# A change to a kernel

A Trainium2 kernel in raw Bass. Each change is traced through the code before it is run; then its result is given, and at the end why.

## The inputs

From the reference program:

~~~python
kernel_name = 'mk_dlrm_tower_d1_rec_r8_e28dc5'
~~~

The reference program's inputs, by name, type and shape:

~~~text
dense_ctx: float32 [512, 16]
ids: int32 [512, 39]
tbl_0: float32 [125000, 16]
tbl_1: float32 [12500, 16]
tbl_2: float32 [125000, 16]
tbl_3: float32 [125000, 16]
tbl_4: float32 [1250, 16]
tbl_5: float32 [125000, 16]
tbl_6: float32 [125000, 16]
tbl_7: float32 [12500, 16]
tbl_8: float32 [1250, 16]
tbl_9: float32 [125000, 16]
tbl_10: float32 [1000, 16]
tbl_11: float32 [1250, 16]
tbl_12: float32 [1250, 16]
tbl_13: float32 [1250, 16]
tbl_14: float32 [12500, 16]
tbl_15: float32 [12500, 16]
tbl_16: float32 [12500, 16]
tbl_17: float32 [1250, 16]
tbl_18: float32 [1000, 16]
tbl_19: float32 [12500, 16]
tbl_20: float32 [1000, 16]
tbl_21: float32 [1250, 16]
tbl_22: float32 [125000, 16]
tbl_23: float32 [125000, 16]
tbl_24: float32 [1000, 16]
tbl_25: float32 [1000, 16]
tbl_26: float32 [1000, 16]
tbl_27: float32 [12500, 16]
tbl_28: float32 [1000, 16]
tbl_29: float32 [12500, 16]
tbl_30: float32 [1250, 16]
tbl_31: float32 [1000, 16]
tbl_32: float32 [125000, 16]
tbl_33: float32 [1000, 16]
tbl_34: float32 [1250, 16]
tbl_35: float32 [12500, 16]
tbl_36: float32 [125000, 16]
tbl_37: float32 [1250, 16]
tbl_38: float32 [1000, 16]
W_top1: float32 [400, 512]
b_top1: float32 [512]
W_top2: float32 [512, 256]
b_top2: float32 [256]
W_top3: float32 [256, 1]
L0_rec_W0: float32 [128, 1521]
L0_rec_b0: float32 [128]
L0_rec_W1: float32 [128, 4992]
L0_rec_b1: float32 [128]
L0_rec_W2: float32 [128, 4992]
L0_rec_b2: float32 [128]
~~~

## The kernel

This version passes the check below. Parts that the changes do not touch are left out, as marked.

~~~python
from contextlib import ExitStack
import numpy as np
import concourse.bass as bass
from concourse import mybir
F32 = mybir.dt.float32
F32R = mybir.dt.float32r
BF16 = mybir.dt.bfloat16
I32 = mybir.dt.int32
ALU = mybir.AluOpType
ACT = mybir.ActivationFunctionType
AX = mybir.AxisListType
BATCH, FIELDS, DIM, HID = 512, 39, 16, 128
P = 128
TILE = 512
ROWS = TILE // DIM
STEPS = BATCH // ROWS
BLOCKS = BATCH // P
PER_BLOCK = STEPS // BLOCKS
G_COLUMNS = FIELDS + 1
PARTS = 3
STACK = PARTS * FIELDS
L0_TILES = 7
J_GROUP, K_GROUP = 8, 16
A_GROUPS = -(-FIELDS // J_GROUP)
B_GROUPS = HID // K_GROUP
PAIRS = A_GROUPS * B_GROUPS // 2
A_PAIRS = B_GROUPS // 2
RING, RING_LOW = 5, 4
SUB = TILE // P
SUB_ROWS = P // DIM
QUART = DIM // 4
TOP1, TOP2 = 512, 256
L2_ROWS = P
LOW_LAG = 3
DMA_INC = 16
CONSTANTS = 8
SEL0, SELA = L0_TILES * P, A_GROUPS * P
SEL_COLUMNS = SEL0 + SELA + FIELDS
LAST = L0_TILES - 1
LAST_ROWS = 32
MEMBERS = L0_TILES * FIELDS
SQUARES = L0_TILES - 2
EARLY_FIELDS = 33
POOL_DOUBLES = [9, 12, 12, 12] + 2 * [12, 9, 12, 12] + [13, 13, 13, 13]
GATHERS = [0, 10, 10, 10, 9, 18, 7, 7, 7] + 7 * [0]
POOL_START = 6
CLOCK_BEFORE_TURNS, CLOCK_BEFORE_SUMS, CLOCK_BEFORE_STEPS = 18, 3, 20
TURNS = {1: [(14, 0)], 2: [(2, 1), (7, 2), (12, 3)]}
TURN_LAG = 4
SPLIT_STEP, SPLIT_AT = 1, 9
def takers(step):
    first = POOL_START if step == 0 else 0
    n, of = POOL_DOUBLES[step], PAIRS - first
    return ["dve"] * first + ["pool" if (i + 1) * n // of > i * n // of else "dve" for i in range(of)]
def build(nc, ids, tables, dense, w0a, w0b, w1, w2, wt1, wt2, wt3, bias, bt1, bt2, selections, members, mask, eye, out):
    ctx = ExitStack()
    with ctx:
        def sb(name, shape, dt=F32):
            return ctx.enter_context(nc.sbuf_tensor(name, shape, dt))
        def sem(name):
            return ctx.enter_context(nc.semaphore(name))
        idx = sb("idx", [P, BLOCKS, FIELDS], I32)
        emb = sb("emb", [P, 2, FIELDS * DIM])
        parts = sb("parts", [STACK, 2 * P * DIM], BF16)
        w1_high = sb("w1_high", [P, A_GROUPS * B_GROUPS, HID], F32R)
        w1_low = sb("w1_low", [P, A_GROUPS * B_GROUPS, HID], F32R)
        w0_high = sb("w0_high", [P, L0_TILES, HID], F32R)
        w0_low = sb("w0_low", [P, L0_TILES, HID], F32R)
        w2_sb = sb("w2_sb", [P, FIELDS, HID])
        Z = sb("Z", [P, RING, 2 * TILE])
# ... lines 71 to 73 left out
        z0_high = sb("z0_high", [P, 2, TILE], F32R)
        z0_low = sb("z0_low", [P, 2, TILE], F32R)
# ... lines 76 to 80 left out
        G = sb("G", [P, G_COLUMNS, L2_ROWS])
        res = sb("res", [P, 3, BATCH])
        split_sb = sb("split_sb", [P, DIM * STACK], BF16)
# ... lines 84 to 95 left out
        wt3_sb = sb("wt3_sb", [P, TOP2 // P])
        z0 = [x2T[:].rearrange("p a b -> p (a b)"), z0_odd[:, 0:TILE]]
        w1_stage = Z[:].rearrange("p r c -> p (r c)")[:, 0:A_GROUPS * B_GROUPS * HID]
        setup_flat = G[:].rearrange("p j b -> p (j b)")
        sel_stage = setup_flat[0:STACK, 0:SEL_COLUMNS]
        members_sb = setup_flat[:, SEL_COLUMNS:SEL_COLUMNS + MEMBERS].rearrange("p (t f) -> p t f", f=FIELDS)
        sel_end = SEL_COLUMNS + MEMBERS
        w0_stage, w0b_stage = (setup_flat[:, sel_end + n * L0_TILES * HID:sel_end + (n + 1) * L0_TILES * HID]
                               for n in range(2))
        top_flat = x1_rep[:].rearrange("p b c -> p (b c)")
        wt1_sb = top_flat[:, 0:2 * TOP1].rearrange("p (c n) -> p c n", c=2)
        wt2_sb = top_flat[:, 2 * TOP1:2 * TOP1 + TOP1 // P * TOP2].rearrange("p (c n) -> p c n", c=TOP1 // P)
        wt1_early = emb[:].rearrange("p a b -> p (a b)")[:, 0:2 * TOP1].rearrange("p (c n) -> p c n", c=2)
        dense_sb = split_sb[:].bitcast(F32)[0:DIM, 0:BATCH]
        h_flat = Z[:].rearrange("p r c -> p (r c)")
        h1 = h_flat[:, 0:TOP1 // P * BATCH].rearrange("p (c n) -> p c n", c=TOP1 // P)
        y_sb = h_flat[0:1, (TOP1 + TOP2) // P * BATCH:((TOP1 + TOP2) // P + 1) * BATCH]
        h2 = h_flat[:, TOP1 // P * BATCH:(TOP1 + TOP2) // P * BATCH].rearrange("p (c n) -> p c n", c=TOP2 // P)
        bank = [ctx.enter_context(nc.psum_tensor(f"bank{i}", [P, TILE], F32)) for i in range(8)]
        bank_a, bank_s, bank_x1, bank_x2, bank_r2 = bank[0:2], bank[2:4], bank[4], [bank[5], bank[7]], bank[6]
        bank_h1, bank_l2 = [bank_x1, bank_x2[0], bank_r2, bank_a[0]], bank_a[1]
        idx_in, w1_in, w0_in, w0b_in, w2_in = (sem(n) for n in ("idx_in", "w1_in", "w0_in", "w0b_in", "w2_in"))
        const_in, early_in, top_in, y_out = (sem(n) for n in ("const_in", "early_in", "top_in", "y_out"))
        gathered0_early = sem("gathered0_early")
        gathered = [sem("gathered0"), sem("gathered1")] + [sem("gathered_later")] * (BLOCKS - 2)
        w1_high_ready, w1_low_ready, w0_summed, w0_ready, w0_high_ready, w0_low_ready, bias_ready, sel_ready = (
            sem(n) for n in ("w1_high_ready", "w1_low_ready", "w0_summed", "w0_ready", "w0_high_ready",
                             "w0_low_ready", "bias_ready", "sel_ready"))
        taken_off = sem("taken_off")
        high_ready = sem("high_ready")
        rest_ready = sem("rest_ready")
        mid_ready = sem("mid_ready")
        low_ready = sem("low_ready")
        eye_ready = sem("eye_ready")
        turned = sem("turned")
# ... lines 131 to 136 left out
        l0_done = sem("l0_done")
# ... lines 138 to 144 left out
        z_low_pool = sem("z_low_pool")
        used = sem("used")
        x2_ready = sem("x2_ready")
        x2_pooled = sem("x2_pooled")
        x0_turned = sem("x0_turned")
        x2_turned = sem("x2_turned")
        diag_ready = sem("diag_ready")
        x2T_ready = sem("x2T_ready")
        g_done = sem("g_done")
        g_ready = sem("g_ready")
        l2_done = sem("l2_done")
        res2_ready = sem("res2_ready")
        h1_done, h1_ready, h2_done, h2_ready, y_done, y_ready = (
            sem(n) for n in ("h1_done", "h1_ready", "h2_done", "h2_ready", "y_done", "y_ready"))
        def wait(eng, semaphore, value):
            if not isinstance(value, int) or value > 0:
                eng.wait_ge(semaphore, value)
        def part_wait(eng):
            eng.wait_ge(const_in, CONSTANTS * DMA_INC)
        def taker(blk, q, i):
            return takers(PER_BLOCK * (blk if isinstance(blk, int) else 1) + q)[i]
        def low_count(who, blk, q, i):
            if not isinstance(blk, int):
                per_block = low_count(who, 2, 0, -1) - low_count(who, 1, 0, -1)
                return (blk - 1) * per_block + low_count_in(who, 1, q, i)
            return low_count_in(who, blk, q, i)
        def low_count_in(who, blk, q, i):
            n = 0
            for step in range(PER_BLOCK * blk + q + 1):
                kinds = takers(step)
                n += sum(k == who for k in (kinds if step < PER_BLOCK * blk + q else kinds[:i + 1]))
            return n
        def before(blk, q, i, back):
            i -= back
            if i < 0:
                i, q = i + PAIRS, q - 1
            if q < 0:
                if isinstance(blk, int) and blk == 0:
                    return None
                q += PER_BLOCK
                blk = blk - 1
            return blk, q, i
        def wait_low(eng, blk, q, i):
            who = taker(blk, q, i)
            eng.wait_ge(z_low_pool if who == "pool" else z_low_dve, low_count(who, blk, q, i))
        def splits(blk):
            return blk + 2
        def is_last(blk):
            return isinstance(blk, int) and blk == BLOCKS - 1
        def turns(blk, q):
            return [] if is_last(blk) else [(at, m, 4 * (blk + 1) + m) for at, m in TURNS.get(q, [])]
        def has_next(blk, q):
            return not (isinstance(blk, int) and PER_BLOCK * blk + q == STEPS - 1)
        def is_step(blk, q, n):
            return isinstance(blk, int) and PER_BLOCK * blk + q == n
        def parity(blk):
            return blk % 2 if isinstance(blk, int) else blk * (-1) + 2
        def tile_columns(blk, q, at=0, size=TILE):
            half = parity(blk)
            if q < 0 or q >= PER_BLOCK:
                half = (1 - half) if isinstance(blk, int) else blk - 1
            return parts[:, bass.ds(half * (P * DIM) + (q % PER_BLOCK) * TILE + at, size)]
        def next_block_columns(blk, quarter):
            half = (1 - parity(blk)) if isinstance(blk, int) else blk - 1
            cols = parts[:, bass.ds(half * (P * DIM), P * DIM)].rearrange("p (b d) -> p b d", d=DIM)
            return cols[:, :, QUART * quarter:QUART * (quarter + 1)]
        def rows_by_dim(rows):
            return rows.rearrange("p (f d) -> p d f", d=DIM)
        def rows_after(blk):
            return emb[:].rearrange("p a b -> p (a b)")[:, bass.ds((blk - 1) * (FIELDS * DIM), FIELDS * DIM)]
# ... lines 215 to 218 left out
        def _(sp):
            sp.dma_start(idx[:], ids).then_inc(idx_in, DMA_INC)
            for dst, src in ((eye_sb[:], eye), (sel_stage, selections),
                             (setup_flat[:, SEL_COLUMNS:sel_end], members), (mask_sb[:], mask),
                             (bias_sb[:, 0:3], bias), (bt1_sb[:], bt1), (bt2_sb[:], bt2), (wt3_sb[:], wt3)):
                sp.dma_start(dst, src).then_inc(const_in, DMA_INC)
            sp.dma_start(w1_stage, w1).then_inc(w1_in, DMA_INC)
            sp.dma_start(w0_stage, w0a).then_inc(w0_in, DMA_INC)
            sp.dma_start(w0b_stage, w0b).then_inc(w0b_in, DMA_INC)
            sp.dma_start(w2_sb[:], w2).then_inc(w2_in, DMA_INC)
            def spread_x1(t):
                if isinstance(t, int) and t == 0:
                    sp.wait_ge(x1_ready, 1)
                for pair in range(A_PAIRS):
                    wait(sp, z_ready, PAIRS * (t - 1) + PAIRS - A_PAIRS + pair + 1 if has_tile_before(t) else 0)
                    for b in (2 * pair, 2 * pair + 1):
                        rows = x1[K_GROUP * b:K_GROUP * (b + 1), :]
                        sp.dma_start(x1_rep[:, b, :], rows.unsqueeze(1).to_broadcast([K_GROUP, J_GROUP, TILE])
                                     ).then_inc(x1_spread[pair], DMA_INC)
            def has_tile_before(t):
                return not (isinstance(t, int) and t == 0)
            def steps(blk):
                for q in range(PER_BLOCK):
                    if has_next(blk, q):
                        spread_x1(PER_BLOCK * blk + q + 1)
            spread_x1(0)
            steps(0)
            with sp.Fori(1, BLOCKS - 1) as blk:
                steps(blk)
            sp.wait_ge(parts_ready, 4 * BLOCKS)
            sp.dma_start(wt1_early[:, 0], wt1[0:P, :]).then_inc(early_in, DMA_INC)
            sp.dma_start(wt1_early[0:DIM, 1], wt1[3 * P:3 * P + DIM, :]).then_inc(early_in, DMA_INC)
            sp.dma_start(dense_sb, dense).then_inc(early_in, DMA_INC)
            steps(BLOCKS - 1)
            sp.wait_ge(z_ready, PAIRS * STEPS)
            sp.dma_start(wt1_sb, wt1[P:3 * P, :].rearrange("(c p) n -> p c n", p=P)).then_inc(top_in, DMA_INC)
            sp.dma_start(wt2_sb, wt2.rearrange("(c p) n -> p c n", p=P)).then_inc(top_in, DMA_INC)
            sp.wait_ge(y_ready, 1)
            sp.dma_start(out.rearrange("b o -> o b"), y_sb).then_inc(y_out, DMA_INC)
            sp.wait_ge(y_out, DMA_INC)
        @block.gpsimd
        def _(pool):
            def gather(blk, f):
                pool.indirect_dma_start(emb[:, blk % 2, f * DIM:(f + 1) * DIM], None, tables[f],
                                        bass.IndirectOffsetOnAxis(ap=idx[:, blk, f:f + 1], axis=0)
                                        ).then_inc(gathered0_early if blk == 0 and f < EARLY_FIELDS else gathered[blk],
                                                   DMA_INC)
            def gather_next():
                blk, f = todo.pop(0)
                if f == 0:
                    pool.wait_ge(rest_ready, splits(blk - 2))
                    wait(pool, gathered[blk], (blk - 2) * FIELDS * DMA_INC)
                gather(blk, f)
            pool.wait_ge(idx_in, DMA_INC)
            for b in range(2):
                for f in range(FIELDS):
                    gather(b, f)
            todo = [(b, f) for b in range(2, BLOCKS) for f in range(FIELDS)]
            for step in range(STEPS):
                blk, q = divmod(step, PER_BLOCK)
                for i in range(PAIRS):
                    if taker(blk, q, i) == "pool":
                        pool.wait_ge(z_high_ready, PAIRS * step + i + 1)
                        wait(pool, used, PAIRS * step + i + 1 - RING_LOW)
                        pool.tensor_tensor(Z_low[:, i % RING_LOW, :], Z[:, i % RING, :],
                                           Z_high[:, i % RING, :].bitcast(F32), ALU.subtract).then_inc(z_low_pool, 1)
                    n = GATHERS[step]
                    if (i + 1) * n // PAIRS > i * n // PAIRS:
                        gather_next()
        @block.scalar
        def _(act):
            def copy(dst, src):
                return nc.scalar.copy(dst, src)
            def keep_quarter(blk, m, number, src):
                part_wait(act)
                act.wait_ge(turned, number + 1)
                if m == 0 and not (isinstance(blk, int) and blk <= 0):
                    act.wait_ge(x0_turned, PER_BLOCK * blk)
                copy(next_block_columns(blk, m), src[0:STACK, :].rearrange("p (d b) -> p b d", d=QUART)
                     ).then_inc(parts_ready, 1)
            def square(t, k, rest_read=None):
                z = z0[k % 2]
                if k == 0:
                    wait(act, g_done, SUB * (t - 2))
                if k == 1 and rest_read is not None:
                    act.wait_ge(low_ready, rest_read)
                act.wait_ge(l0_spread, L0_TILES * t + k + 1)
                wait(act, z0_low_ready, L0_TILES * t + max(k - 1, 0))
                nc.scalar.activation(z, bank_s[k % 2][:], ACT.Square).then_inc(z0_ready, 1)
            def square_high(t, k):
                act.wait_ge(z0_ready, L0_TILES * t + k + 1)
                if k < 2:
                    wait(act, l0_done, L0_TILES * t)
                else:
                    act.wait_ge(l0_high_done, LAST * t + k - 1)
                copy(z0_high[:, k % 2, :], z0[k % 2]).then_inc(z0_high_ready, 1)
            def evacuate_x1(t):
                act.wait_ge(l0_done, L0_TILES * (t + 1))
                wait(act, x1_pooled, t)
                nc.scalar.activation(x1[:], bank_x1[:], ACT.Identity, bias=bias_sb[:, 0:1]).then_inc(x1_ready, 1)
            def diagonal(n):
                act.wait_ge(x0_turned, n)
                wait(act, g_done, SUB * (n - 1))
                x0_cols = bank_s[0][:, 0:SUB * FIELDS].rearrange("p (s j) -> p s j", j=FIELDS)
                for b in range(SUB_ROWS):
                    last = nc.scalar.activation(x0_diag[:, :, b, 0:FIELDS], x0_cols, ACT.Copy, scale=mask_sb[:, b:b + 1])
                last.then_inc(diag_ready, 1)
            def evacuate_x2(n, q):
                act.wait_ge(used, PAIRS * n)
                wait(act, x2_turned, n - 1)
                nc.scalar.activation(x2[:], bank_x2[q % 2][:], ACT.Identity,
                                     bias=bias_sb[:, 1:2]).then_inc(x2_ready, 1)
            def evacuate_x2T(n, squares_done):
                act.wait_ge(x2_turned, n)
                wait(act, g_done, SUB * (n - 1))
                wait(act, z0_low_ready, squares_done)
                copy(x2T[:].rearrange("p a b -> p (a b)"), bank_s[1][:]).then_inc(x2T_ready, 1)
            def evacuate_g(n, tile, sub, blocks_done):
                act.wait_ge(g_done, SUB * (n - 1) + sub + 1)
                if tile == 0 and sub == 0:
                    wait(act, l2_done, blocks_done)
                    wait(act, x2_pooled, blocks_done)
                at = ROWS * tile + SUB_ROWS * sub
                copy(G[:, :, at:at + SUB_ROWS].rearrange("p j b -> p b j"),
                     bank_s[sub % 2][:, 0:SUB_ROWS * G_COLUMNS].rearrange("p (b j) -> p b j", j=G_COLUMNS)
                     ).then_inc(g_ready, 1)
            def keep_pooled_x2(number):
                part_wait(act)
                act.wait_ge(g_ready, PER_BLOCK * SUB * (number + 1))
                copy(res[:, 1, bass.ds(number * P, P)], G[:, FIELDS, :]).then_inc(x2_pooled, 1)
            def evacuate_res2(number, src=bank_r2):
                part_wait(act)
                act.wait_ge(l2_done, number + 1)
                nc.scalar.activation(res[:, 2, bass.ds(number * L2_ROWS, L2_ROWS)], src[:, 0:L2_ROWS], ACT.Identity,
                                     bias=bias_sb[:, 3:4]).then_inc(res2_ready, 1)
            act.wait_ge(const_in, CONSTANTS * DMA_INC)
            nc.scalar.mul(bias_sb[:, 3:4], bias_sb[:, 2:3], float(DIM)).then_inc(bias_ready, 1)
            copy(sel_sb[:], sel_stage).then_inc(sel_ready, 1)
            copy(x0_diag[:, :, :, FIELDS], mask_sb[:].unsqueeze(1).to_broadcast([P, SUB, SUB_ROWS]))
# ... lines 358 to 374 left out
            def steps(blk, next_rows=None, next_gathered=None, next_count=None):
                for q in range(PER_BLOCK):
                    n = PER_BLOCK * blk + q
                    t = n + 1
                    todo = turns(blk, q)
                    for i in range(PAIRS):
                        if i == 4 and not is_step(blk, q, 0):
                            evacuate_x2(n, q - 1)
                        for k in range(L0_TILES):
                            if i == 4 + k and has_next(blk, q):
                                square(t, k, splits(blk) + 1 if q == SPLIT_STEP + 1 and not is_last(blk) else None)
                        if i == 13 and has_next(blk, q):
                            evacuate_x1(t)
                        if q == SPLIT_STEP and not is_last(blk):
                            if i == SPLIT_AT:
                                part_wait(act)
                                act.wait_ge(next_gathered, next_count)
                                wait(act, turned, 4 * (blk + 1))
                                copy(split[:, :, 0, :], rows_by_dim(next_rows)).then_inc(high_ready, 1)
                            if i == SPLIT_AT + 4:
                                act.wait_ge(rest_ready, splits(blk) + 1)
                                copy(split[:, :, 1, :], rest).then_inc(mid_ready, 1)
                        for at, m, number in todo:
                            if i == at + TURN_LAG:
                                keep_quarter(blk, m, number, bank_x2[(q - 1) % 2])
                        if not is_step(blk, q, 0):
                            if i == 13:
                                diagonal(n)
                                evacuate_x2T(n, L0_TILES * (t + 1 if has_next(blk, q) else STEPS))
                            if q == 1 and not is_step(blk, q, 1):
                                if i == 14:
                                    keep_pooled_x2(blk - 1)
                                if i == 16:
                                    evacuate_res2(blk - 1)
                            if i >= 16:
                                evacuate_g(n, (q - 1) % PER_BLOCK, i - 16, blk)
                        act.wait_ge(z_ready, PAIRS * n + i + 1)
                        wait(act, used, PAIRS * n + i + 1 - RING)
                        copy(Z_high[:, i % RING, :], Z[:, i % RING, :]).then_inc(z_high_ready, 1)
                        for k in range(L0_TILES):
                            if i == 4 + k and has_next(blk, q):
                                square_high(t, k)
# ... lines 417 to 428 left out
            for m in range(TOP1 // P):
                act.wait_ge(h1_done, m + 1)
                nc.scalar.activation(h1[:, m, :], bank_h1[m][:], ACT.Relu, bias=bt1_sb[:, m:m + 1]).then_inc(h1_ready, 1)
            for m in range(TOP2 // P):
                act.wait_ge(h2_done, m + 1)
                nc.scalar.activation(h2[:, m, :], bank_s[m][:], ACT.Relu, bias=bt2_sb[:, m:m + 1]).then_inc(h2_ready, 1)
            act.wait_ge(y_done, 1)
            copy(y_sb, bank_l2[0:1, :]).then_inc(y_ready, 1)
        @block.vector
        def _(dve):
            def l0_low(t, k):
                dve.wait_ge(z0_high_ready, L0_TILES * t + k + 1)
                if k < LAST:
                    wait(dve, l0_done, L0_TILES * t + max(k - 1, 0))
                    nc.vector.tensor_tensor(z0_low[:, k % 2, :], z0[k % 2], z0_high[:, k % 2, :].bitcast(F32),
                                            ALU.subtract).then_inc(z0_low_ready, 1)
                else:
                    third = slice(2 * LAST_ROWS, 3 * LAST_ROWS)
                    high = z0_high[third, k % 2, :]
                    nc.vector.tensor_tensor(high, z0[k % 2][third, :], high.bitcast(F32),
                                            ALU.subtract).then_inc(z0_low_ready, 1)
            def pool_x1(t):
                part_wait(dve)
                dve.wait_ge(x1_ready, t + 1)
                nc.vector.reduce_sum(res[:, 0, bass.ds(t * ROWS, ROWS)],
                                     x1[:].rearrange("p (b d) -> p b d", d=DIM), AX.X).then_inc(x1_pooled, 1)
            def low_part(at):
                blk, q, i = at
                n = PER_BLOCK * blk + q
                dve.wait_ge(z_high_ready, PAIRS * n + i + 1)
                wait(dve, used, PAIRS * n + i + 1 - RING_LOW)
                nc.vector.tensor_tensor(Z_low[:, i % RING_LOW, :], Z[:, i % RING, :], Z_high[:, i % RING, :].bitcast(F32),
                                        ALU.subtract).then_inc(z_low_dve, 1)
            dve.wait_ge(w0_in, DMA_INC)
            dve.wait_ge(w0b_in, DMA_INC)
            nc.vector.tensor_tensor(w0_stage, w0_stage, w0b_stage, ALU.add).then_inc(w0_summed, 1)
            dve.wait_ge(w0_summed, 1)
            nc.vector.tensor_scalar(w0_stage, w0_stage, 0.5, None, ALU.mult).then_inc(w0_summed, 1)
            dve.wait_ge(taken_off, 1)
            squares = w0_stage[0:FIELDS, SQUARES * HID:(SQUARES + 1) * HID]
            nc.vector.tensor_tensor(squares, squares, bank_x1[0:FIELDS, 0:HID], ALU.subtract).then_inc(w0_ready, 1)
            dve.wait_ge(w0_high_ready, 1)
            nc.vector.tensor_tensor(w0_low[:].rearrange("p t h -> p (t h)"), w0_stage,
                                    w0_high[:].rearrange("p t h -> p (t h)").bitcast(F32), ALU.subtract).then_inc(w0_low_ready, 1)
            dve.wait_ge(w0_low_ready, 1)
            second = slice(LAST_ROWS, 2 * LAST_ROWS)
            nc.vector.tensor_copy(w0_high[second, LAST, :], w0_low[second, LAST, :].bitcast(F32)).then_inc(w0_low_ready, 1)
            dve.wait_ge(w1_high_ready, 1)
            nc.vector.tensor_tensor(w1_low[:].rearrange("p t h -> p (t h)"), w1_stage,
                                    w1_high[:].rearrange("p t h -> p (t h)").bitcast(F32), ALU.subtract).then_inc(w1_low_ready, 1)
            for n, (fields, done) in enumerate(first_batches):
                dve.wait_ge(done, (fields.stop - fields.start) * DMA_INC)
                dve.wait_ge(high_ready, n + 1)
                nc.vector.tensor_tensor(rest[:, :, fields], first_rows[:, :, fields], split[:, :, 0, fields],
                                        ALU.subtract).then_inc(rest_ready, 1)
                dve.wait_ge(mid_ready, n + 1)
                nc.vector.tensor_tensor(split[:, :, 2, fields], rest[:, :, fields], split[:, :, 1, fields],
                                        ALU.subtract).then_inc(low_ready, 1)
            for m in (1, 3):
                dve.wait_ge(turned, m + 1)
                nc.vector.tensor_copy(next_block_columns(-1, m), bank[m][0:STACK, :].rearrange("p (d b) -> p b d", d=QUART)
                                      ).then_inc(parts_ready, 1)
            dve.wait_ge(const_in, CONSTANTS * DMA_INC)
            for k in range(L0_TILES):
                l0_low(0, k)
            pool_x1(0)
            def steps(blk, next_rows=None, next_gathered=None, next_count=None):
                for q in range(PER_BLOCK):
                    n = PER_BLOCK * blk + q
                    t = n + 1
                    for i in range(PAIRS):
                        if has_next(blk, q):
                            for k in range(L0_TILES):
                                if i == 6 + k:
                                    l0_low(t, k)
                            if i == 15:
                                pool_x1(t)
                        if q == SPLIT_STEP and not is_last(blk):
                            if i == SPLIT_AT + 3:
                                dve.wait_ge(next_gathered, next_count)
                                dve.wait_ge(high_ready, splits(blk) + 1)
                                dve.wait_ge(z0_low_ready, L0_TILES * t + LAST)
                                nc.vector.tensor_tensor(rest, rows_by_dim(next_rows), split[:, :, 0, :],
                                                        ALU.subtract).then_inc(rest_ready, 1)
                            if i == SPLIT_AT + 6:
                                dve.wait_ge(mid_ready, splits(blk) + 1)
                                nc.vector.tensor_tensor(split[:, :, 2, :], rest, split[:, :, 1, :],
                                                        ALU.subtract).then_inc(low_ready, 1)
                        a, b = i // A_PAIRS, 2 * (i % A_PAIRS)
                        if i % A_PAIRS == 0:
                            dve.wait_ge(a_ready, A_GROUPS * n + a + 1)
                        if i < A_PAIRS:
                            dve.wait_ge(x1_spread[i], 2 * DMA_INC * (n + 1))
                        last_user = before(blk, q, i, RING)
                        if last_user is not None:
                            wait_low(dve, *last_user)
                        nc.vector.tensor_tensor(
                            Z[:, i % RING, :].rearrange("p (u c) -> p u c", u=2),
                            bank_a[(q + a) % 2][:].unsqueeze(1).to_broadcast([P, 2, TILE]),
                            x1_rep[:, b:b + 2, :], ALU.mult).then_inc(z_ready, 1)
                        due = before(blk, q, i, LOW_LAG)
                        if due is not None and taker(*due) == "dve":
                            low_part(due)
# ... lines 532 to 539 left out
        def _(pe):
            mm = nc.tensor.matmul
            def turn_quarter(m, dst):
                for d in range(QUART):
                    last = mm(dst[0:STACK, P * d:P * (d + 1)], split[:, QUART * m + d].rearrange("p a f -> p (a f)"),
                              eye_bf[:], start=True, stop=True)
                last.then_inc(turned, 1)
            def keep_clock(count):
                for _ in range(count):
                    mm(bank_r2[:], sel_sb[:, SEL0:SEL0 + P], sel_sb[:, 0:TILE], start=True, stop=True)
            def l0_select(blk, q, k):
                mm(bank_s[k % 2][:], sel0_sb[:, k, :], tile_columns(blk, q),
                   start=True, stop=True).then_inc(l0_spread, 1)
            def l0_high(t, k):
                if k == 0:
                    wait(pe, x1_ready, t)
                pe.wait_ge(z0_high_ready, L0_TILES * t + k + 1)
                mm(bank_x1[:], w0_low[:, k, :], z0_high[:, k % 2, :], start=(k == 0), stop=False)
                mm(bank_x1[:], w0_high[:, k, :], z0_high[:, k % 2, :],
                   start=False, stop=False).then_inc(l0_high_done, 1)
            def l0_low(t, k):
                pe.wait_ge(z0_low_ready, L0_TILES * t + k + 1)
                if k < LAST:
                    mm(bank_x1[:], w0_high[:, k, :], z0_low[:, k % 2, :], start=False, stop=False).then_inc(l0_done, 1)
                else:
                    mm(bank_x1[:], w0_high[0:3 * LAST_ROWS, k, :], z0_high[0:3 * LAST_ROWS, k % 2, :],
                       start=False, stop=True).then_inc(l0_done, 1)
            def select_fields(blk, q, a):
                mm(bank_a[(q + a) % 2][:], selA_sb[:, a, :], tile_columns(blk, q),
                   start=True, stop=True).then_inc(a_ready, 1)
            def high_products(n, q, i):
                pe.wait_ge(z_high_ready, PAIRS * n + i + 1)
                for u in range(2):
                    for w in (w1_high, w1_low):
                        mm(bank_x2[q % 2][:], w[:, 2 * i + u, :], Z_high[:, i % RING, u * TILE:(u + 1) * TILE],
                           start=(i == 0 and u == 0 and w is w1_high), stop=False)
            def low_products(at):
                blk, q, i = at
                wait_low(pe, blk, q, i)
                for u in range(2):
                    last = mm(bank_x2[q % 2][:], w1_high[:, 2 * i + u, :], Z_low[:, i % RING_LOW, u * TILE:(u + 1) * TILE],
                              start=False, stop=(i == PAIRS - 1 and u == 1))
                last.then_inc(used, 1)
            def turn_x0(blk, q):
                for s in range(SUB):
                    last = mm(bank_s[0][:, s * FIELDS:(s + 1) * FIELDS], tile_columns(blk, q - 1, s * P, P),
                              selT_sb[:], start=True, stop=True)
                last.then_inc(x0_turned, 1)
            def turn_x2(n):
                pe.wait_ge(x2_ready, n)
                for s in range(SUB):
                    last = nc.tensor.transpose(bank_s[1][:, s * P:(s + 1) * P], x2[:, s * P:(s + 1) * P], eye_sb[:])
                last.then_inc(x2_turned, 1)
            def g_product(n, sub):
                if sub == 0:
                    pe.wait_ge(diag_ready, n)
                    pe.wait_ge(x2T_ready, n)
                if sub >= 2:
                    pe.wait_ge(g_ready, SUB * (n - 1) + sub - 1)
                mm(bank_s[sub % 2][:, 0:SUB_ROWS * G_COLUMNS], x2T[:, sub, :],
                   x0_diag[:, sub].rearrange("p b j -> p (b j)"), start=True, stop=True).then_inc(g_done, 1)
            def l2_product(number, j, dst=bank_r2):
                if j == 0:
                    pe.wait_ge(g_ready, PER_BLOCK * SUB * (number + 1))
                    wait(pe, res2_ready, number)
                last = mm(dst[:, 0:L2_ROWS], w2_sb[:, j, :], G[:, j, :], start=(j == 0), stop=(j == FIELDS - 1))
                if j == FIELDS - 1:
                    last.then_inc(l2_done, 1)
            pe.wait_ge(const_in, CONSTANTS * DMA_INC)
            pe.wait_ge(w0_summed, 2)
            for k in range(L0_TILES):
# ... lines 611 to 615 left out
            keep_clock(CLOCK_BEFORE_TURNS)
            pe.wait_ge(eye_ready, 1)
            pe.wait_ge(low_ready, 2)
            for m in (0, 1, 2, 3):
                turn_quarter(m, bank[m])
            keep_clock(CLOCK_BEFORE_SUMS)
            pe.wait_ge(parts_ready, 4)
            pe.wait_ge(w0_low_ready, 2)
            for k in range(L0_TILES):
                if k >= 2:
                    pe.wait_ge(z0_ready, k - 1)
                l0_select(0, 0, k)
                if k >= 1:
                    l0_high(0, k - 1)
                if k >= 2:
                    l0_low(0, k - 2)
            for k in range(LAST - 1, L0_TILES):
                l0_low(0, k)
            for a in range(2):
                select_fields(0, 0, a)
            pe.wait_ge(w1_low_ready, 1)
            pe.wait_ge(w2_in, DMA_INC)
            keep_clock(CLOCK_BEFORE_STEPS)
            def free_of_step_before(blk, q, b):
                n = PER_BLOCK * blk + q
                if is_step(blk, q, 0) or is_step(blk, q, 1):
                    pe.wait_ge(z0_ready, L0_TILES * (n + 1) - b)
                else:
                    pe.wait_ge(g_ready, SUB * (n - 1) - 1 + b)
            def steps(blk):
                for q in range(PER_BLOCK):
# ... lines 647 to 649 left out
                    for i in range(PAIRS):
# ... lines 651 to 681 left out
                                turn_x0(blk, q)
                            if i == 10:
                                if has_next(blk, q):
                                    pe.wait_ge(z0_ready, L0_TILES * t + L0_TILES - 1)
                                else:
                                    free_of_step_before(blk, q, 1)
                                turn_x2(n)
                            if 13 <= i < 13 + SUB:
                                g_product(n, i - 13)
                            if q == 1 and not is_step(blk, q, 1):
                                for j in range(3 * i, min(3 * i + 3, FIELDS)):
                                    l2_product(blk - 1, j)
                        if i % A_PAIRS == 1:
                            a = i // A_PAIRS
                            if a + 2 < A_GROUPS or has_next(blk, q):
                                pe.wait_ge(z_ready, PAIRS * n + A_PAIRS * (a + 1))
                                if a + 2 < A_GROUPS:
                                    select_fields(blk, q, a + 2)
                                else:
                                    select_fields(blk, q + 1, a + 2 - A_GROUPS)
                        if not has_next(blk, q) and i in (12, 14, 16):
                            top1_early((i - 12) // 2)
                        if i == 0:
                            wait(pe, x2_ready, n - 1)
                            if q - 1 in TURNS and not is_last(blk):
                                wait(pe, parts_ready, 4 * (blk + 1) + TURNS[q - 1][-1][1] + 1)
                        high_products(n, q, i)
                        late = before(blk, q, i, 1)
                        if late is not None:
                            low_products(late)
            def top1(m, c, weights, start=False, stop=False):
                rows = P if c < 3 else DIM
                rhs = res[:, c, :] if c < 3 else dense_sb
                return mm(bank_h1[m][:], weights[0:rows, m * P:(m + 1) * P], rhs, start=start, stop=stop)
            def top1_early(m):
                pe.wait_ge(early_in, 3 * DMA_INC)
                pe.wait_ge(x1_pooled, STEPS)
                top1(m, 0, wt1_early[:, 0], start=True)
                top1(m, 3, wt1_early[:, 1])
            steps(0)
            with pe.Fori(1, BLOCKS - 1) as blk:
                steps(blk)
            steps(BLOCKS - 1)
            free_of_step_before(BLOCKS, 0, 0)
            turn_x0(BLOCKS, 0)
            low_products((BLOCKS - 1, PER_BLOCK - 1, PAIRS - 1))
            free_of_step_before(BLOCKS, 0, 1)
            pe.wait_ge(z_ready, PAIRS * STEPS)
            top1_early(3)
            turn_x2(STEPS)
            pe.wait_ge(top_in, 2 * DMA_INC)
            for sub in range(SUB):
                g_product(STEPS, sub)
            for j in range(FIELDS):
                l2_product(BLOCKS - 1, j, bank_l2)
            pe.wait_ge(x2_pooled, BLOCKS)
            for m in range(TOP1 // P):
                top1(m, 1, wt1_sb[:, 0])
            pe.wait_ge(res2_ready, BLOCKS)
            for m in range(TOP1 // P):
                top1(m, 2, wt1_sb[:, 1], stop=True).then_inc(h1_done, 1)
            for c in range(TOP1 // P):
                pe.wait_ge(h1_ready, c + 1)
                for m in range(TOP2 // P):
                    last = mm(bank_s[m][:], wt2_sb[:, c, m * P:(m + 1) * P], h1[:, c, :], start=(c == 0), stop=(c == 3))
                    if c == TOP1 // P - 1:
                        last.then_inc(h2_done, 1)
            for c in range(TOP2 // P):
                pe.wait_ge(h2_ready, c + 1)
                last = mm(bank_l2[0:1, :], wt3_sb[:, c:c + 1], h2[:, c, :], start=(c == 0), stop=(c == 1))
            last.then_inc(y_done, 1)
def layouts(v):
    f = np.arange(FIELDS)
    w0 = v["L0_rec_W0"].reshape(HID, FIELDS, FIELDS)
    w0a = np.zeros((P, L0_TILES, HID), np.float32)
    w0b = np.zeros((P, L0_TILES, HID), np.float32)
    sel0 = np.zeros((STACK, L0_TILES, P), np.float32)
    members = np.zeros((P, L0_TILES, FIELDS), np.float32)
# ... lines 760 to 763 left out
        for at in ([row] if tile < LAST else [row, row + LAST_ROWS, row + 2 * LAST_ROWS]):
# ... lines 765 to 769 left out
        if j != g:
            members[row, tile, [j, g]] = 1
    selA = np.zeros((STACK, A_GROUPS, P), np.float32)
    for a in range(A_GROUPS):
        for p in range(P):
            j = J_GROUP * a + p % J_GROUP
            if j < FIELDS:
                selA[[j, j + FIELDS, j + 2 * FIELDS], a, p] = 1
    selT = np.tile(np.eye(FIELDS, dtype=np.float32), (PARTS, 1))
    w1 = np.zeros((HID, A_GROUPS * J_GROUP, HID), np.float32)
    w1[:, :FIELDS] = v["L0_rec_W1"].reshape(HID, FIELDS, HID)
    w1 = w1.reshape(HID, A_GROUPS, J_GROUP, B_GROUPS, K_GROUP).transpose(4, 2, 1, 3, 0).reshape(P, -1)
    return {
        "ids": v["ids"].reshape(BLOCKS, P, FIELDS).transpose(1, 0, 2),
        "dense": v["dense_ctx"].T,
        "w0a": w0a.reshape(P, -1),
        "w0b": w0b.reshape(P, -1),
        "w1": w1,
        "w2": v["L0_rec_W2"].reshape(HID, FIELDS, HID).transpose(2, 1, 0),
        "wt1": v["W_top1"],
        "wt2": v["W_top2"],
        "wt3": v["W_top3"].reshape(TOP2 // P, P).T,
        "bias": np.stack([v["L0_rec_b0"], v["L0_rec_b1"], v["L0_rec_b2"]], axis=1),
        "bt1": v["b_top1"].reshape(TOP1 // P, P).T,
        "bt2": v["b_top2"].reshape(TOP2 // P, P).T,
        "selections": np.concatenate([sel0.reshape(STACK, -1), selA.reshape(STACK, -1), selT], axis=1),
        "members": members.reshape(P, -1),
        "mask": np.repeat(np.eye(SUB_ROWS, dtype=np.float32), DIM, axis=0),
        "eye": np.eye(P, dtype=np.float32),
    }
def kernel(**inputs):
    import concourse.bacc as bacc
    from concourse.bass_utils import run_bass_kernel_spmd
# ... lines 803 to 805 left out
    def given(name, a):
        arrays[name] = np.ascontiguousarray(a)
        return nc.dram_tensor(name, a.shape, mybir.dt.from_np(a.dtype), kind="ExternalInput").ap()
    args = {k: given(f"in_{k}", a) for k, a in layouts(v).items()}
    tables = [given(f"in_tbl_{f}", v[f"tbl_{f}"]) for f in range(FIELDS)]
    out = nc.dram_tensor("out_y", (BATCH, 1), F32, kind="ExternalOutput").ap()
    build(nc, tables=tables, out=out, **args)
    return run_bass_kernel_spmd(nc, [arrays], core_ids=[0]).results[0]["out_y"]
~~~

## The check

Each version is built for the chip and then run in the instruction-level simulator with its race detector on. The run must end, and the outputs must be finite and agree with the reference within bounds. A version can fail by a data race, a semaphore race, a deadlock, NaN or inf, wrong values, a read of memory that it has not written, or a refusal by the build. The simulator fills memory that was never written with NaN and refuses most reads of bytes that still belong to an earlier tile. The race detector takes semaphore waits and drains, with what follows from them, as order. Queue order serves between TensorE's matmuls and transposes, except in the row-tile case below; on another engine it does not order a compute instruction's write after an earlier compute instruction's read, whatever the distance. It also counts as data races, when nothing orders them, two engines on one PSUM bank and 32-partition quadrant, reads included; two matmuls from different row tiles of one tiling mode into one bank and quadrant; and two Pool instructions in which different Q7 cores both read or both write the same 16 partitions, the cores being counted from each operand's start partition. A wait on an engine's compute instruction covers its earlier compute instructions. Most reads of SBUF or PSUM bytes last written under another tensor's name are refused, padding included.

## Change 1, to the kernel above

~~~diff
--- before.py
+++ after.py
@@ -25,6 +25,7 @@
 B_GROUPS = HID // K_GROUP
 PAIRS = A_GROUPS * B_GROUPS // 2
 A_PAIRS = B_GROUPS // 2
+FIELDS_AT, FIELDS_AT_FIRST = 1, 2
 RING, RING_LOW = 5, 4
 SUB = TILE // P
 SUB_ROWS = P // DIM
@@ -41,18 +42,28 @@
 MEMBERS = L0_TILES * FIELDS
 SQUARES = L0_TILES - 2
 EARLY_FIELDS = 33
-POOL_DOUBLES = [9, 12, 12, 12] + 2 * [12, 9, 12, 12] + [13, 13, 13, 13]
-GATHERS = [0, 10, 10, 10, 9, 18, 7, 7, 7] + 7 * [0]
-POOL_START = 6
-CLOCK_BEFORE_TURNS, CLOCK_BEFORE_SUMS, CLOCK_BEFORE_STEPS = 18, 3, 20
+FIRST_BLOCK = ["DDPDPDPDPDPDPDPDPDPD",
+               "DDPDPDPDPDPDPDPDPDPD",
+               "DDPDPDPDPDPDPDPDPDPD",
+               "DDPDPDPDPDPDPDPDPDPD"]
+LOOP_BLOCKS = ["DDPDPDPDPDPDPDPDPDPD",
+               "DDPDPDPDPDPDPDPDPDPD",
+               "DDPDPDPDPDPDPDPDPDPD",
+               "DDPDPDPDPDPDPDPDPDPD"]
+LAST_BLOCK = ["DDPDPDPDPDPDPDPDPDPD",
+              "DDPDPDPDPDPDPDPDPDPD",
+              "DDPDPDPDPDPDPDPDPDPD",
+              "DDPDPDPDPDPDPDPDPDPD"]
+LOW_PARTS = FIRST_BLOCK + (BLOCKS - 2) * LOOP_BLOCKS + LAST_BLOCK
+GATHERS_BEFORE = 32
+GATHERS = [7, 6, 10, 10, 10, 16, 9, 9, 8] + 7 * [0]
+CLOCK_BEFORE_TURNS, CLOCK_BEFORE_SUMS, CLOCK_AT_SUMS, CLOCK_BEFORE_STEPS = 18, 3, 7, 28
 TURNS = {1: [(14, 0)], 2: [(2, 1), (7, 2), (12, 3)]}
 TURN_LAG = 4
-SPLIT_STEP, SPLIT_AT = 1, 9
+SPLIT_STEP, SPLIT_AT = 1, 11
 def takers(step):
-    first = POOL_START if step == 0 else 0
-    n, of = POOL_DOUBLES[step], PAIRS - first
-    return ["dve"] * first + ["pool" if (i + 1) * n // of > i * n // of else "dve" for i in range(of)]
-def build(nc, ids, tables, dense, w0a, w0b, w1, w2, wt1, wt2, wt3, bias, bt1, bt2, selections, members, mask, eye, out):
+    return [{"D": "dve", "P": "pool"}[who] for who in LOW_PARTS[step]]
+def build(nc, ids, tables, dense, w0a, w0b, w1, w2, wt1, wt1_dense, wt2, wt3, bias, bt1, bt2, selections, members, mask, eye, out):
     ctx = ExitStack()
     with ctx:
         def sb(name, shape, dt=F32):
@@ -105,8 +116,12 @@
         top_flat = x1_rep[:].rearrange("p b c -> p (b c)")
         wt1_sb = top_flat[:, 0:2 * TOP1].rearrange("p (c n) -> p c n", c=2)
         wt2_sb = top_flat[:, 2 * TOP1:2 * TOP1 + TOP1 // P * TOP2].rearrange("p (c n) -> p c n", c=TOP1 // P)
-        wt1_early = emb[:].rearrange("p a b -> p (a b)")[:, 0:2 * TOP1].rearrange("p (c n) -> p c n", c=2)
-        dense_sb = split_sb[:].bitcast(F32)[0:DIM, 0:BATCH]
+        emb_flat = emb[:].rearrange("p a b -> p (a b)")
+        wt1_early = emb_flat[:, 0:TOP1]
+        context_rows = 3 * LAST_ROWS
+        context_w_stage = emb_flat[0:context_rows, TOP1:2 * TOP1]
+        context_stage = split_sb[:].bitcast(F32)[0:context_rows, 0:BATCH]
+        context, context_w = z0_high[0:context_rows, 0, :], z0_low[0:context_rows, 0, :]
         h_flat = Z[:].rearrange("p r c -> p (r c)")
         h1 = h_flat[:, 0:TOP1 // P * BATCH].rearrange("p (c n) -> p c n", c=TOP1 // P)
         y_sb = h_flat[0:1, (TOP1 + TOP2) // P * BATCH:((TOP1 + TOP2) // P + 1) * BATCH]
@@ -115,7 +130,8 @@
         bank_a, bank_s, bank_x1, bank_x2, bank_r2 = bank[0:2], bank[2:4], bank[4], [bank[5], bank[7]], bank[6]
         bank_h1, bank_l2 = [bank_x1, bank_x2[0], bank_r2, bank_a[0]], bank_a[1]
         idx_in, w1_in, w0_in, w0b_in, w2_in = (sem(n) for n in ("idx_in", "w1_in", "w0_in", "w0b_in", "w2_in"))
-        const_in, early_in, top_in, y_out = (sem(n) for n in ("const_in", "early_in", "top_in", "y_out"))
+        const_in, early_in, context_in, top_in, y_out = (
+            sem(n) for n in ("const_in", "early_in", "context_in", "top_in", "y_out"))
         gathered0_early = sem("gathered0_early")
         gathered = [sem("gathered0"), sem("gathered1")] + [sem("gathered_later")] * (BLOCKS - 2)
         w1_high_ready, w1_low_ready, w0_summed, w0_ready, w0_high_ready, w0_low_ready, bias_ready, sel_ready = (
@@ -154,6 +170,7 @@
         g_ready = sem("g_ready")
         l2_done = sem("l2_done")
         res2_ready = sem("res2_ready")
+        dense_ready = sem("dense_ready")
         h1_done, h1_ready, h2_done, h2_ready, y_done, y_ready = (
             sem(n) for n in ("h1_done", "h1_ready", "h2_done", "h2_ready", "y_done", "y_ready"))
         def wait(eng, semaphore, value):
@@ -246,9 +263,9 @@
             with sp.Fori(1, BLOCKS - 1) as blk:
                 steps(blk)
             sp.wait_ge(parts_ready, 4 * BLOCKS)
-            sp.dma_start(wt1_early[:, 0], wt1[0:P, :]).then_inc(early_in, DMA_INC)
-            sp.dma_start(wt1_early[0:DIM, 1], wt1[3 * P:3 * P + DIM, :]).then_inc(early_in, DMA_INC)
-            sp.dma_start(dense_sb, dense).then_inc(early_in, DMA_INC)
+            sp.dma_start(wt1_early, wt1[0:P, :]).then_inc(early_in, DMA_INC)
+            sp.dma_start(context_w_stage, wt1_dense).then_inc(context_in, DMA_INC)
+            sp.dma_start(context_stage, dense).then_inc(context_in, DMA_INC)
             steps(BLOCKS - 1)
             sp.wait_ge(z_ready, PAIRS * STEPS)
             sp.dma_start(wt1_sb, wt1[P:3 * P, :].rearrange("(c p) n -> p c n", p=P)).then_inc(top_in, DMA_INC)
@@ -265,15 +282,16 @@
                                                    DMA_INC)
             def gather_next():
                 blk, f = todo.pop(0)
-                if f == 0:
+                if f == 0 and blk >= 2:
                     pool.wait_ge(rest_ready, splits(blk - 2))
                     wait(pool, gathered[blk], (blk - 2) * FIELDS * DMA_INC)
                 gather(blk, f)
             pool.wait_ge(idx_in, DMA_INC)
-            for b in range(2):
-                for f in range(FIELDS):
-                    gather(b, f)
-            todo = [(b, f) for b in range(2, BLOCKS) for f in range(FIELDS)]
+            for f in range(FIELDS):
+                gather(0, f)
+            todo = [(b, f) for b in range(1, BLOCKS) for f in range(FIELDS)]
+            for _ in range(GATHERS_BEFORE):
+                gather_next()
             for step in range(STEPS):
                 blk, q = divmod(step, PER_BLOCK)
                 for i in range(PAIRS):
@@ -514,6 +532,16 @@
                                 dve.wait_ge(mid_ready, splits(blk) + 1)
                                 nc.vector.tensor_tensor(split[:, :, 2, :], rest, split[:, :, 1, :],
                                                         ALU.subtract).then_inc(low_ready, 1)
+                        if not has_next(blk, q) and i == 3:
+                            second, third = (slice(n * LAST_ROWS, (n + 1) * LAST_ROWS) for n in (1, 2))
+                            dve.wait_ge(context_in, 2 * DMA_INC)
+                            dve.wait_ge(l0_done, L0_TILES * STEPS)
+                            nc.vector.tensor_copy(context, context_stage).then_inc(dense_ready, 1)
+                            nc.vector.tensor_copy(context_w, context_w_stage).then_inc(dense_ready, 1)
+                            for part, whole, at in ((context, context_stage, third), (context_w, context_w_stage, second)):
+                                dve.wait_ge(dense_ready, 2)
+                                nc.vector.tensor_tensor(part[at], whole[at], part[at].bitcast(F32),
+                                                        ALU.subtract).then_inc(dense_ready, 1)
                         a, b = i // A_PAIRS, 2 * (i % A_PAIRS)
                         if i % A_PAIRS == 0:
                             dve.wait_ge(a_ready, A_GROUPS * n + a + 1)
@@ -625,6 +653,8 @@
                 if k >= 2:
                     pe.wait_ge(z0_ready, k - 1)
                 l0_select(0, 0, k)
+                if k == 1:
+                    keep_clock(CLOCK_AT_SUMS)
                 if k >= 1:
                     l0_high(0, k - 1)
                 if k >= 2:
@@ -691,7 +721,7 @@
                             if q == 1 and not is_step(blk, q, 1):
                                 for j in range(3 * i, min(3 * i + 3, FIELDS)):
                                     l2_product(blk - 1, j)
-                        if i % A_PAIRS == 1:
+                        if i % A_PAIRS == (FIELDS_AT_FIRST if is_step(blk, q, 0) else FIELDS_AT):
                             a = i // A_PAIRS
                             if a + 2 < A_GROUPS or has_next(blk, q):
                                 pe.wait_ge(z_ready, PAIRS * n + A_PAIRS * (a + 1))
@@ -709,15 +739,14 @@
                         late = before(blk, q, i, 1)
                         if late is not None:
                             low_products(late)
-            def top1(m, c, weights, start=False, stop=False):
-                rows = P if c < 3 else DIM
-                rhs = res[:, c, :] if c < 3 else dense_sb
-                return mm(bank_h1[m][:], weights[0:rows, m * P:(m + 1) * P], rhs, start=start, stop=stop)
+            def top1(m, c, weights, of=slice(0, BATCH), start=False, stop=False):
+                return mm(bank_h1[m][:, of], weights[:, m * P:(m + 1) * P], res[:, c, of], start=start, stop=stop)
             def top1_early(m):
-                pe.wait_ge(early_in, 3 * DMA_INC)
+                pe.wait_ge(early_in, DMA_INC)
                 pe.wait_ge(x1_pooled, STEPS)
-                top1(m, 0, wt1_early[:, 0], start=True)
-                top1(m, 3, wt1_early[:, 1])
+                top1(m, 0, wt1_early, start=True)
+                pe.wait_ge(dense_ready, 4)
+                mm(bank_h1[m][:], context_w[:, m * P:(m + 1) * P], context[:], start=False, stop=False)
             steps(0)
             with pe.Fori(1, BLOCKS - 1) as blk:
                 steps(blk)
@@ -730,13 +759,16 @@
             top1_early(3)
             turn_x2(STEPS)
             pe.wait_ge(top_in, 2 * DMA_INC)
+            blocks_before, last_block = slice(0, BATCH - P), slice(BATCH - P, BATCH)
+            pe.wait_ge(x2_pooled, BLOCKS - 1)
             for sub in range(SUB):
                 g_product(STEPS, sub)
+                top1(sub, 1, wt1_sb[:, 0], blocks_before)
             for j in range(FIELDS):
                 l2_product(BLOCKS - 1, j, bank_l2)
             pe.wait_ge(x2_pooled, BLOCKS)
             for m in range(TOP1 // P):
-                top1(m, 1, wt1_sb[:, 0])
+                top1(m, 1, wt1_sb[:, 0], last_block)
             pe.wait_ge(res2_ready, BLOCKS)
             for m in range(TOP1 // P):
                 top1(m, 2, wt1_sb[:, 1], stop=True).then_inc(h1_done, 1)
@@ -779,14 +811,20 @@
     w1 = np.zeros((HID, A_GROUPS * J_GROUP, HID), np.float32)
     w1[:, :FIELDS] = v["L0_rec_W1"].reshape(HID, FIELDS, HID)
     w1 = w1.reshape(HID, A_GROUPS, J_GROUP, B_GROUPS, K_GROUP).transpose(4, 2, 1, 3, 0).reshape(P, -1)
+    dense = np.zeros((3 * LAST_ROWS, BATCH), np.float32)
+    wt1_dense = np.zeros((3 * LAST_ROWS, TOP1), np.float32)
+    for n in range(3):
+        dense[n * LAST_ROWS:n * LAST_ROWS + DIM] = v["dense_ctx"].T
+        wt1_dense[n * LAST_ROWS:n * LAST_ROWS + DIM] = v["W_top1"][3 * HID:]
     return {
         "ids": v["ids"].reshape(BLOCKS, P, FIELDS).transpose(1, 0, 2),
-        "dense": v["dense_ctx"].T,
+        "dense": dense,
         "w0a": w0a.reshape(P, -1),
         "w0b": w0b.reshape(P, -1),
         "w1": w1,
         "w2": v["L0_rec_W2"].reshape(HID, FIELDS, HID).transpose(2, 1, 0),
         "wt1": v["W_top1"],
+        "wt1_dense": wt1_dense,
         "wt2": v["W_top2"],
         "wt3": v["W_top3"].reshape(TOP2 // P, P).T,
         "bias": np.stack([v["L0_rec_b0"], v["L0_rec_b1"], v["L0_rec_b2"]], axis=1),
~~~

### Trace

1. Hunks in order.
- Constants: adds `FIELDS_AT, FIELDS_AT_FIRST = 1, 2`. `takers` now reads strings, gathers are redistributed with `GATHERS_BEFORE = 32`, clock counts change, and `SPLIT_AT` goes from 9 to 11. `build` gains `wt1_dense`.
- Views: `wt1_early` is emb columns 0:512 and `context_w_stage` is emb rows 0:96, columns 512:1024. `context_stage` is in split_sb, `context` in z0_high slot 0, `context_w` in z0_low slot 0.
- Semaphores `context_in` and `dense_ready` are new.
- SP: three DMAs, new targets.
- Pool: block 1 gathers go through `todo`.
- DVE: copies and subtractions at i == 3 of the last step.
- PE: `keep_clock(7)` at k == 1; later field selection in step 0; `top1_early` uses context; chunk 1 is split into columns 0:384 and 384:512.
- Layouts: dense and its weights in three 32-row copies.

2. Do the strings have the right lengths? "DD" plus nine "PD" is 20 = PAIRS, and rows are 4 + 2*4 + 4 = 16 = STEPS. Even i >= 2 is Pool, the rest DVE. For symbolic blk, `low_count` uses a per-block constant and `taker` takes block 1. At blk = 1 with `before` reaching block 0, the count is the sum through block 1 minus one block. All rows are identical, so this gives exactly block 0's count.

3. Rings under the new takers. Z_low slot i%4: Pool writes slots 2 and 0, DVE 3 and 1 (slot 0 also at i = 0). Both wait `used >= 20*step+i+1-4`, so the slot's last PE reader has finished; i = 4 after i = 0 by another engine is ordered likewise. Z slot i%5 is rewritten after `wait_low` of i-5, and that low part waited for z_high. Z_high slot i-5 is released by `used`, which follows the low part. Cycle check: PE low(i-1) needs DVE past z(i+2), and z(i+2) needs low(i-3), which needs used up to i-6 or so. PE is past that.

4. Gathers. 7+6+10+10+10+16+9+9+8 = 85, plus 32 is 117 = 3*39, so `todo` is neither emptied early nor left over. Step 0 ends at index 38: all of block 1 is issued before step 1. ACT needs it at step 1, i = 11. Index 39 (block 2, f = 0) falls in step 1 and waits `rest_ready >= 2`, the two first batches, so emb half 0 is free. Step 5 starts at index 75; 78 (block 3) comes at i = 4, after block 2's last at i = 3. It waits rest_ready 3 (made in step 1) and gathered_later 624. Block 2's data is needed at step 5, i = 11, after that. Block 3 ends in step 8 and is needed in step 9. With 624 waited before block 3 starts, no block 3 increment can satisfy block 2's wait. Block 1 takes no wait, and is the first writer of its half among gathers.

5. Does `SPLIT_AT = 11` deadlock against the turn at (14, 0)? ACT: high at i = 11, mid at 15. DVE: rest at 14, low at 17. The PE turn lines are left out; assume the turn sits at i = 14 and waits for low_ready. At that point low_products(12) has been issued, so used reaches 13. DVE at 17 needs z16: group 4 selected at PE i = 9, low(11) its own. It needs low_part(13): used >= 10, z_high 13. It needs mid: ACT finished 14, z_high(14) wanting used >= 10. Both hold.

6. Other ACT work before i = 15 includes `evacuate_x1` and `evacuate_x2T` at 13. The former stood ahead of mid before as well, and the latter needs turn_x2 at PE i = 10 and l0_low k = 6 at DVE i = 12. `keep_pooled_x2` needs g evacuations of step q = 0. None needs PE past 14. PE i = 15 wants g_ready from ACT i = 16, which lies after mid; mid wants DVE 14 only. `keep_quarter` at ACT 18 follows. The `rest` write waits z0_low_ready 7t+6, and square k = 1 of q = 2 waits low_ready. No cycle.

7. Field selection in step 0: i = 2, 6, 10, 14, 18. At i = 4a+2 PE waits z_ready 4(a+1), index 4a+3, then overwrites the bank of group a. Group a+2 is wanted by DVE at 4a+8. At i = 14: z15 waits low(10), Pool, used >= 7; PE has 13. At i = 18: z19 waits low(14), used >= 11, and DVE's low(15) wants 12; PE has 17. Step 1's groups 0 and 1 come at i = 14 and 18. It closes. The neighbouring lines 651 to 681 are left out.

8. `keep_clock(7)` writes bank_r2, which the printed setup lines give only to clock matmuls here. PE order covers it.

9. The staging DMAs. They wait `parts_ready >= 16`: every quarter was copied, so turned 16, low_ready and rest_ready all lie behind, and the gathers behind those. So emb (1248 columns, 1024 used) and split_sb (1872 bf16 = 936 fp32, 512 used) have no reader left. parts_ready reaches 16 in step 10, before SP needs the last block. wt1_dense is 96x512 and dense 96x512, matching; W_top1 rows from 384 give DIM = 16. Pad rows are zeros, written by the DMA, so no NaN.

10. DVE at step 15, i = 3. `context_in >= 32` is the full count of both DMAs; the Trainium skill's page "DMA: Bandwidth & Descriptors" says only the full count means landed. `l0_done >= 112`: each PE low waited z0_low_ready, after z0_high_ready, so old writes and reads of both buffers by ACT, DVE and PE lie behind. It comes from step 14's l0 work, so DVE does not wait for PE ahead of itself.
The two copies touch different tensors. Each subtraction waits dense_ready 2, covering both copies on the same engine; the skill's VectorE page warns that a same-engine read-after-write needs this. Increments come only from DVE, so no semaphore race. Operands start at partition 64 in both inputs, then at 32 in both: equal quadrants.

11. Values. context rows: xh, xh, xl; context_w rows: wh, wl, wh. The product sum is xh*wh + xh*wl + xl*wh; the missing term is tiny. `n` in the generator has its own scope, so the step number stays 15. Both operands are F32R, K = 96 from partition 0, N = 512. PE waits dense_ready 4.

12. Banks at the end. `top1_early` starts the group with a full 512-column matmul; by the PSUM page `start` clears bits bank-wide, and later ones add. bank_h1[1] is bank_x2[0], evacuated before step 15's i = 4 products; the last step uses bank_x2[1]. Is splitting chunk 1 complete? 0:384 after each g_product (banks 0..3, bank 3 = bank_a[0] started by top1_early(3)), and 384:512 later, start False: every column once. res[:,1,0:384] is covered by x2_pooled 3, reached in step 13; the last 128 by x2_pooled 4. wt1_sb is covered by top_in 32. No other engine touches these banks until h1_done.

13. Weighing: no fault found. The riskiest new access is the reuse of z0_high/z0_low slot 0 as context, closed by `dve.wait_ge(l0_done, L0_TILES * STEPS)` and `pe.wait_ge(dense_ready, 4)`. Next is the later split against the turn at i = 14, partly resting on lines left out. The forecast is a pass.

Verdict before the run: it passes the check (chance of passing: 88 in 100).

### Result

The version passed the check.

## Why change 1 passed

A near version deadlocked:

~~~text
DeadlockException: Deadlock detected!
simulate(): machine quiescent with 40 timeline(s) still parked — deadlock:
  core 0 I-1537: parked on SemWait { wait: SyncWait { sync_type: semaphore, id: 111, ant_name: Some("gathered1"), wait_mode: sem_ge_imm, wait_value: Some(624), wait_reg: None }, receive_overhead_ns: 4 }
  core 0 I-3607: parked on SemWait { wait: SyncWait { sync_type: semaphore, id: 131, ant_name: Some("z0_high_ready"), wait_mode: sem_ge_imm, wait_value: Some(20), wait_reg: None }, receive_overhead_ns: 11 }
[cut]
~~~

From that version to this one (the hunks that bear on the fault; 12 others are left out):

~~~diff
--- before.py
+++ after.py
@@ -43,17 +43,26 @@
 SQUARES = L0_TILES - 2
 EARLY_FIELDS = 33
-POOL_DOUBLES = [9, 12, 12, 12] + 2 * [12, 9, 12, 12] + [13, 13, 13, 13]
-GATHERS_BEFORE = 22
-GATHERS = [12, 10, 10, 10, 10, 13, 10, 10, 10] + 7 * [0]
-POOL_START = 6
-CLOCK_BEFORE_TURNS, CLOCK_BEFORE_SUMS, CLOCK_BEFORE_STEPS = 18, 3, 20
+FIRST_BLOCK = ["DDPDPDPDPDPDPDPDPDPD",
+               "DDPDPDPDPDPDPDPDPDPD",
+               "DDPDPDPDPDPDPDPDPDPD",
+               "DDPDPDPDPDPDPDPDPDPD"]
+LOOP_BLOCKS = ["DDPDPDPDPDPDPDPDPDPD",
+               "DDPDPDPDPDPDPDPDPDPD",
+               "DDPDPDPDPDPDPDPDPDPD",
+               "DDPDPDPDPDPDPDPDPDPD"]
+LAST_BLOCK = ["DDPDPDPDPDPDPDPDPDPD",
+              "DDPDPDPDPDPDPDPDPDPD",
+              "DDPDPDPDPDPDPDPDPDPD",
+              "DDPDPDPDPDPDPDPDPDPD"]
+LOW_PARTS = FIRST_BLOCK + (BLOCKS - 2) * LOOP_BLOCKS + LAST_BLOCK
+GATHERS_BEFORE = 32
+GATHERS = [7, 6, 10, 10, 10, 16, 9, 9, 8] + 7 * [0]
+CLOCK_BEFORE_TURNS, CLOCK_BEFORE_SUMS, CLOCK_AT_SUMS, CLOCK_BEFORE_STEPS = 18, 3, 7, 28
 TURNS = {1: [(14, 0)], 2: [(2, 1), (7, 2), (12, 3)]}
 TURN_LAG = 4
-SPLIT_STEP, SPLIT_AT = 1, 9
+SPLIT_STEP, SPLIT_AT = 1, 11
 def takers(step):
-    first = POOL_START if step == 0 else 0
-    n, of = POOL_DOUBLES[step], PAIRS - first
-    return ["dve"] * first + ["pool" if (i + 1) * n // of > i * n // of else "dve" for i in range(of)]
-def build(nc, ids, tables, dense, w0a, w0b, w1, w2, wt1, wt2, wt3, bias, bt1, bt2, selections, members, mask, eye, out):
+    return [{"D": "dve", "P": "pool"}[who] for who in LOW_PARTS[step]]
+def build(nc, ids, tables, dense, w0a, w0b, w1, w2, wt1, wt1_dense, wt2, wt3, bias, bt1, bt2, selections, members, mask, eye, out):
     ctx = ExitStack()
     with ctx:
~~~

The place most easily broken is block 1's data. ACT, in step 1 at `SPLIT_AT`, runs `act.wait_ge(next_gathered, next_count)` ahead of that step's `copy(Z_high...)`. Pool must therefore issue all 39 gathers of block 1 (39 * 16 = 624) without needing that copy.

Here `GATHERS_BEFORE = 32` plus `GATHERS[0] = 7` is 39, so the last is issued in step 0, before Pool reaches any step 1 wait.

The near version had 22 + 12 = 34, leaving five for step 1. With 10 per step they fall at i = 1, 3, 5, 7, 9. `POOL_DOUBLES[1] = 12` gives i = 9 to Pool, and the subtraction precedes `gather_next()`. Pool waited `z_high_ready >= 30` before the fifth gather, while ACT at `SPLIT_AT = 9` waited for that gather before making `Z_high` 9: a cycle.

The message shows `gathered1` at 624. The park on `z0_high_ready` 20 is likely DVE's `l0_low(2, 5)`, starved by the halted ACT; the message names no engines. The deciding rule is the code's: each engine runs its queue in order, so a wait holds back everything behind it. `SPLIT_AT = 11` also differs and would itself move the wait past i = 9; that change alone was not run.

On a chip. No chip run of this version is shown, and a pass in the simulator leaves that open.

The trace in hindsight. The forecast was right. Step 4 decided it: 32 + 7 = 39 gathers issued before step 1, with ACT needing them at step 1, i = 11. Step 5 assumed the PE turn at i = 14, and steps 5 to 7 lean on the partly left-out PE loop; the pass shows no deadlock there in the simulator. Step 8 judged `bank_r2` from printed setup lines only. The pass also settles, for the simulator, the reuse of `z0_high` and `z0_low` for the context and the column split of chunk 1. The closing step ranked that reuse as riskiest, while the near version broke at the gather count that step 4 had closed.

To carry over. When DMAs are moved into a compute loop, count how many are issued before the consumer's wait, and check that no compute wait ahead of the last one on the issuing queue needs something the consumer makes only after that wait.
